# A change to a kernel

A Trainium2 kernel in raw Bass. Each change is traced through the code before it is run; then its result is given, and at the end why.

## The inputs

From the reference program:

~~~python
kernel_name = 'mk_sandwich_d1_jaxref_r8_70da3d'
~~~

The reference program's inputs, by name, type and shape:

~~~text
L0_attn_x: float32 [4, 512, 256]
L0_attn_Wqkv: float32 [256, 768]
L0_attn_Wlr: float32 [256, 12]
L0_attn_Wm: float32 [256, 4]
L0_attn_bm: float32 [4]
L0_attn_Ws: float32 [256, 4]
L0_attn_bs: float32 [4]
L0_attn_Wo: float32 [256, 256]
L0_attn_w0: float32 [4, 64, 64]
L0_attn_w1: float32 [4, 64, 64]
L0_attn_w2: float32 [4, 64, 64]
L0_attn_o_norm_g: float32 [64]
L0_attn_qk_scale: float32 [256, 2]
L0_attn_qk_offset: float32 [256, 2]
L0_ffn_proj1: float32 [1024, 256]
L0_ffn_proj1_bias: float32 [1024]
L0_ffn_proj2: float32 [256, 1024]
L0_ffn_proj2_bias: float32 [256]
L0_ffn_gate_w: float32 [256, 8]
~~~

## The kernel

This version passes the check below. Parts that the changes do not touch are left out, as marked.

~~~python
from contextlib import ExitStack
import numpy as np
import concourse.bass as bass
from concourse import mybir
F32 = mybir.dt.float32
ALU = mybir.AluOpType
ACT = mybir.ActivationFunctionType
AX = mybir.AxisListType
P = 128
BATCH, SEQ, DIM = 4, 512, 256
CHUNK = 128
CHUNKS = SEQ // CHUNK
HD = 64
NH = DIM // HD
KC = DIM // P
HID = 1024
HC = HID // P
NAH = 2
SMALL = 5 * NH
LN_EPS = 1e-5
BASE_LR = 0.01
BASE_LR_INV = float(BASE_LR + np.log(-np.expm1(-BASE_LR)))
SCALE = float(P) ** -0.5
NEG = -1.0e30
NS = [(4.0848, -6.8946, 2.927), (3.9505, -6.3029, 2.6377), (3.7418, -5.5913, 2.3037),
      (2.8769, -3.1427, 1.2046), (2.8366, -3.0525, 1.2012)]
NIT = len(NS)
GRAD_GAIN = 4.0
NS_F, NS_E, NS_S = [], [], 1.0
# ... lines 30 to 35 left out
    def __init__(self, sem, per_chunk):
        self.sem, self.per_chunk = sem, per_chunk
    def __call__(self, c, n):
        return self.sem, c * self.per_chunk + n
RISES = dict(
# ... lines 41 to 49 left out
    s_ps=4, masked=4, neg_max=4, prob=4, psum_r=4, pt_ps=4, pT=4, pv_ps=4, comb=4, ct_ps=4, cT=4,
    k_prev=1, v_prev=1, m_prev=1,
    wo_ps=4, wo_st=4, wo_mv=4, wo_var=4, wo_rstd=4, wo_n=4, x1=4,
    l2_st=4, l2_mv=4, l2_var=4, l2_rstd=4, xn2=4, nt_ps=4, xn2T=4, f1_ps=8, h=8,
    f2_ps=4, f2=4, f2_st=4, f2_mv=4, f2_var=4, f2_rstd=4, f2_n=4, outb=4,
    x_in=16, x_again=16, stored=64,
)
PROJ_A = [("LN1",), ("XT",), ("SM",)]
QKV = [("QK", b) for b in range(4)]
def update_slots():
    chain = [(kind, it) for it in range(NIT) for kind in ("TX", "NA", "NB", "NX")]
    macros = []
    for m in range(len(chain) + 4):
        slots = []
        for g in range(3):
            k = m - g
            if 0 <= k < len(chain):
                slots.append((chain[k][0], chain[k][1], g))
                if chain[k] == ("NX", NIT - 2):
                    slots.append(("NV", g))
            if k == len(chain):
                slots.append(("RN", g))
            if k == len(chain) + 1:
                slots.append(("WX", g))
        macros.append(slots)
    return macros
def merge(macros, filler):
    cost = {"S": .9, "PT": .3, "PV": .9, "CT": .15, "WO": .9, "NT": .15, "F1": 1.75, "F2": 3.5, "QK": 1.75,
            "VV": .9, "TR": .3, "XT": .6, "SM": .4}
    total = sum(cost.get(s[0], 0) for s in filler)
    out, k, done = [], 0, 0.0
    n = sum(len(m) for m in macros)
    at = 0
    for m in macros:
        for s in m:
            out.append(s)
            at += 1
            while k < len(filler) and done <= total * at / n:
                out.append(filler[k])
                done += cost.get(filler[k][0], 0)
                k += 1
    return out + filler[k:]
ATT = [("S", 0), ("S", 1), ("PT", 0), ("S", 2), ("PV", 0), ("PT", 1), ("S", 3), ("PV", 1), ("CT", 0), ("PT", 2)]
ATT_END = [("PV", 2), ("PT", 3), ("CT", 1), ("WO", 0), ("PV", 3), ("CT", 2), ("WON", 0), ("WO", 1), ("CT", 3),
           ("L2", 0), ("WON", 1), ("WO", 2), ("L2N", 0), ("L2", 1), ("WON", 2), ("WO", 3), ("NT", 0), ("L2N", 1), ("L2", 2),
           ("WON", 3), ("NT", 1), ("L2N", 2), ("L2", 3), ("PRV",)]
MLP_IN = [("NT", 2), ("L2N", 3), ("NT", 3)] + [("F1", n) for n in range(HC)]
MLP_OUT = [("F2", 0), ("F2", 1), ("F2N", 0), ("F2", 2), ("F2N", 1), ("F2", 3), ("F2N", 2), ("F2N", 3)]
def proj(b):
    return [("QK", b), ("VV", b), ("SI", b), ("NQ", b)]
RAW_T = [("TR", u) for u in range(4)]
TTT_T = [("TR", u) for u in range(4, 10)]
FORWARD = [("FW", 0), ("FE", 0), ("FW", 1), ("FE", 1), ("OUT", 0), ("OUT", 1), ("OE",)]
BODY = [("GB", 0), ("DH",), ("GB", 1), ("FW", 0), ("LN1",), ("EL", 0), ("FE", 0), ("XT",), ("ELB", 0), ("FW", 1), ("SM",),
        ("DW", 0), ("EL", 1), ("FE", 1), ("OUT", 0), ("ELB", 1), ("S", 0), ("OUT", 1), ("DW", 1), ("S", 1), ("MU", 0),
        ("OE",), ("SS", 0), ("MU", 1), ("PT", 0), ("SN", 0), ("SS", 1), ("MU", 2), ("OY",), ("S", 2), ("SN", 1), ("SS", 2), ("PT", 1), ("SN", 2)]
BODY += merge(update_slots(), [("S", 3), ("PV", 0), ("PT", 2), ("SP",), ("PV", 1), ("CT", 0), ("MS",)] + ATT_END + [("MM",)]
              + proj(0) + [("NT", 2), ("L2N", 3)] + proj(1) + [("NT", 3)] + [("F1", 0), ("F1", 1), ("F1", 2)]
              + proj(2) + [("F1", 3), ("F1", 4), ("F1", 5)] + proj(3) + [("F1", 6), ("F1", 7)] + RAW_T[:2] + [("F2", 0)]
              + RAW_T[2:] + [("F2", 1)] + TTT_T[:3] + [("F2N", 0), ("F2", 2), ("F2N", 1)] + TTT_T[3:] + [("MP",), ("F2", 3), ("F2N", 2), ("F2N", 3)])
FIRST = [("LN1",), ("XT",), ("SM",), ("SP",), ("MS",), ("MM",)] + proj(0) + proj(1) + proj(2) + proj(3) + RAW_T + TTT_T + [("MP",)]
LAST = [("FW", 0), ("FE", 0), ("FW", 1), ("S", 0), ("FE", 1), ("S", 1), ("OUT", 0), ("OUT", 1), ("OE",), ("PT", 0), ("OY",),
        ("S", 2), ("PV", 0), ("PT", 1), ("S", 3), ("PV", 1), ("CT", 0), ("PT", 2)] + ATT_END[:-1] + MLP_IN + MLP_OUT
WORK_BANKS = {"XT": 2, "SM": 1, "MM": 1, "QK": 1, "VV": 1, "TR": 1, "S": 1, "PT": 1, "PV": 1, "CT": 1, "WO": 1, "NT": 1,
              "F1": 1, "F2": 1}
UPDATE_BANKS = ("SS", "TX", "NB", "NX", "WX")
UPD0, UPD1, GRAM0, GRAM1 = 4, 5, 6, 7
def bank_plan(steps):
    plan, held, turn, upd_turn = {}, set(), 0, 0
    for step in steps:
        kind = step[0]
        if kind == "GB":
            held |= {2 * step[1], 2 * step[1] + 1}
# ... lines 123 to 143 left out
def layer_kernel(nc, x, Wqkv, Wlr, Wm, bm, Ws, bs, Wo, w0, w1, w2, o_norm_g, qk_scale, qk_offset,
                 proj1, proj1_bias, proj2, proj2_bias, out):
    with ExitStack() as ctx:
        def sb(name, *shape):
            return ctx.enter_context(nc.sbuf_tensor(name, [P, *shape], F32))
# ... lines 149 to 158 left out
        def sem(name):
            return ctx.enter_context(nc.semaphore(name))
        gram = ctx.enter_context(nc.psum_tensor("gram", [P, 2, 512], F32))
        upd = [ctx.enter_context(nc.psum_tensor(f"upd{n}", [P, 512], F32)) for n in range(2)]
        work = [ctx.enter_context(nc.psum_tensor(f"work{n}", [P, 2, 512], F32)) for n in range(2)]
        BANK = [work[0][:, 0, :], work[0][:, 1, :], work[1][:, 0, :], work[1][:, 1, :], upd[0][:, :], upd[1][:, :],
# ... lines 165 to 212 left out
        W = sb("W", 3, BATCH * 2, HD)
# ... lines 214 to 221 left out
        M = sb("M", 3, 8, HD)
# ... lines 223 to 227 left out
        X = sb("X", 3, 8, HD)
        XT = sb("XT", 3, 8, HD)
        A = sb("A", 3, 8, HD)
        B = sb("B", 3, 8, HD)
# ... lines 232 to 279 left out
        S = {name: Signal(sem("s_" + name), n) for name, n in RISES.items()}
# ... lines 281 to 290 left out
        MISC = 16 * 7
        def wait_apart(eng, *waits):
            waits = [(sem_, n if isinstance(n, int) else eng.to_reg(n)) for sem_, n in filter(None, waits)]
            eng.wait_ge(consts, 1)
            for sem_, n in waits:
                eng.wait_ge(sem_, n)
        def bcast(ap, n):
            return ap.unsqueeze(len(ap.shape)).to_broadcast([*ap.shape, n])
        def rows(c):
            return x[:, bass.ts(c, CHUNK), :].rearrange("b p d -> p b d")
# ... lines 301 to 332 left out
            def free(bank, signal, c, n, covered_by=()):
                last = owner.get(bank)
                owner[bank] = (signal, c, n)
                return None if last is None or last[0] in covered_by else S[last[0]](*last[1:])
            def take(bank, signal, c, n, covered_by=()):
                last = free(bank, signal, c, n, covered_by)
                if last is not None:
                    pe.wait_ge(*last)
                return BANK[bank]
            def all_read_out(c):
                for name in ("el", "dh", "mom", "gT", "y", "masked", "pT", "comb", "cT", "wo_n", "xn2T", "h", "f2", "ss",
                             "XT", "A", "B", "X"):
                    pe.wait_ge(*S[name](c, 0))
                for name in ("xnT", "small", "mm", "qk_raw", "v_raw", "att_T", "ttt_T", "WT", "W1D"):
                    pe.wait_ge(*S[name](c + 1, 0))
                owner.clear()
            def XT_(bank, c):
                pe.wait_ge(*S["xn"](c, 1))
                for k in range(KC):
                    ps = take(bank[k], "xnT", c, k + 1)
                    for b in range(BATCH):
                        mm_ = pe.transpose(ps[:, b * P:(b + 1) * P], xn[:, b, k * P:(k + 1) * P], ident[:, :])
                    mm_.then_inc(S["xT_ps"].sem, 1)
            def SM(bank, c):
                pe.wait_ge(ld_small, 48)
                ps = take(bank[0], "small", c, 1)
                pe.wait_ge(*S["xnT"](c, 2))
                for b in range(BATCH):
                    for k in range(KC):
                        mm_ = pe.matmul(ps[:, b * SMALL:(b + 1) * SMALL], xnT[:, k, b * P:(b + 1) * P], wsmall[:, k, :],
                                        start=(k == 0), stop=(k == KC - 1))
                mm_.then_inc(S["small_ps"].sem, 1)
            def MM(bank, c):
                ps = BANK[bank[0]]
                wait_apart(pe, free(bank[0], "mm", c, 1), S["ms"](c, 1))
                for i in range(2):
                    mm_ = pe.matmul(ps[64 * i:64 * i + 64, 0:8], ones_avg[:, :],
                                    ms[:, :, 2 * i:2 * i + 2], start=True, stop=True)
                mm_.then_inc(S["mm_ps"].sem, 1)
            def QK(bank, c, b):
                pe.wait_ge(ld_qkv, 16)
                ps = take(bank[0], "qk_raw", c, b + 1)
                pe.wait_ge(*S["xnT"](c, 2))
                for k in range(KC):
                    mm_ = pe.matmul(ps, xnT[:, k, b * P:(b + 1) * P], wqkv[:, k, 0:512], start=(k == 0), stop=(k == KC - 1))
                mm_.then_inc(S["qk_ps"].sem, 1)
            def VV(bank, c, b):
                ps = take(bank[0], "v_raw", c, b + 1)
                for k in range(KC):
                    mm_ = pe.matmul(ps[:, 0:256], xnT[:, k, b * P:(b + 1) * P], wqkv[:, k, 512:768],
                                    start=(k == 0), stop=(k == KC - 1))
                mm_.then_inc(S["v_ps"].sem, 1)
# ... lines 385 to 400 left out
            def GB(c, bp):
                wait_apart(pe, free(2 * bp, "el", c, bp + 1), free(2 * bp + 1, "el", c, bp + 1))
                for y_ in range(2):
                    for j in range(2):
                        b = 2 * bp + y_
                        mm_ = pe.matmul(BANK[2 * bp + y_][:, j * 256:(j + 1) * 256], tttT[:, 1, j, b, :], WT02[:, b, j, :, :, :],
                                        start=True, stop=True)
                mm_.then_inc(S["gba_ps"].sem, 1)
            def DH(c):
                wait_apart(pe, free(GRAM0, "dh", c, 1, ("A", "dh")), free(GRAM1, "dh", c, 1))
                for b in range(BATCH):
                    for j in range(2):
                        at = ((b % 2) * 2 + j) * P
                        mm_ = pe.matmul(BANK[GRAM0 + b // 2][:, at:at + P], tttT[:, 2, j, b, :], W1D[:, b, j, :, :],
                                        start=True, stop=True)
                mm_.then_inc(S["dh_ps"].sem, 1)
# ... lines 417 to 453 left out
            def SS(bank, c, g):
                ps = take(bank[0], "ss", c, g + 1)
                pe.wait_ge(*S["mom_ss"](c, g + 1))
                pe.matmul(ps[:, 0:8], ones_blk[:, :], m_ss[:, g, :], start=True, stop=True).then_inc(S["ss_ps"].sem, 1)
            def TX(bank, c, it, g):
                ps = take(bank[0], "XT", c, 3 * it + g + 1, ("X",) if it else ())
                if it == 0:
                    pe.wait_ge(*S["x0"](c, g + 1))
                else:
                    pe.wait_ge(*S["X"](c, 3 * (it - 1) + g + 1))
                for b in range(BATCH):
                    mm_ = pe.transpose(ps[:, b * P:(b + 1) * P], X[:, g, 2 * b:2 * b + 2, :], ident[:, :])
                mm_.then_inc(S["xt_ps"].sem, 1)
            def NA(c, it, g):
                wait_apart(pe, free(GRAM0, "A", c, 3 * it + g + 1, ("mom", "A")), free(GRAM1, "A", c, 3 * it + g + 1),
                           S["XT"](c, 3 * it + g + 1))
                for b in range(BATCH):
                    for i, j in ((0, 0), (1, 1), (0, 1), (1, 0)):
                        half_ = XT[64 * j:64 * j + 64, g, 2 * b + i, :]
                        mm_ = pe.matmul(BANK[GRAM0 + j][64 * i:64 * i + 64, b * HD:(b + 1) * HD], half_, half_,
                                        start=True, stop=True)
                mm_.then_inc(S["a_ps"].sem, 1)
            def NB(bank, c, it, g):
                ps = BANK[bank[0]]
                wait_apart(pe, free(bank[0], "B", c, 3 * it + g + 1), S["A"](c, 3 * it + g + 1))
                for slot in range(8):
                    for i in range(2):
                        a = A[64 * i:64 * i + 64, g, slot, :]
                        mm_ = pe.matmul(ps[64 * i:64 * i + 64, slot * HD:(slot + 1) * HD], a, a, start=True, stop=True)
                mm_.then_inc(S["b_ps"].sem, 1)
            def NX(bank, c, it, g):
                ps = BANK[bank[0]]
                wait_apart(pe, free(bank[0], "X", c, 3 * it + g + 1, ("B",)), S["B"](c, 3 * it + g + 1))
                for slot in range(8):
                    for i in range(2):
                        mm_ = pe.matmul(ps[64 * i:64 * i + 64, slot * HD:(slot + 1) * HD], B[64 * i:64 * i + 64, g, slot, :],
                                        X[64 * i:64 * i + 64, g, slot, :], start=True, stop=True)
                mm_.then_inc(S["x_ps"].sem, 1)
            def WX(bank, c, g):
                ps = take(bank[0], "WT", c, g + 1)
                pe.wait_ge(*S["W"](c, g + 1))
                for b in range(BATCH):
                    mm_ = pe.transpose(ps[:, b * P:(b + 1) * P], W[:, g, 2 * b:2 * b + 2, :], ident[:, :])
                mm_.then_inc(S["w_ps"].sem, 1)
            def SC(bank, c, b):
                ps = take(bank[0], "masked", c, b + 1)
                if b == 0:
                    pe.wait_ge(*S["att_T"](c + 1, 0))
                    pe.wait_ge(*S["k_prev"](c, 0))
                for hd in range(NAH):
                    mm_ = pe.matmul(ps[:, hd * 256:(hd + 1) * 256], aqT[:, hd, b, :], akT[:, hd, b, :, :], start=True, stop=True)
                mm_.then_inc(S["s_ps"].sem, 1)
            def PT(bank, c, b):
                ps = take(bank[0], "pT", c, b + 1)
                pe.wait_ge(*S["prob"](c, b + 1))
                for n in range(4):
                    mm_ = pe.transpose(ps[:, n * P:(n + 1) * P], prob[:, b % 2, n // 2, (n % 2) * P:(n % 2 + 1) * P], ident[:, :])
                mm_.then_inc(S["pt_ps"].sem, 1)
# ... lines 512 to 521 left out
            def CT(bank, c, b):
                ps = take(bank[0], "cT", c, b + 1, ("comb",))
                pe.wait_ge(*S["comb"](c, b + 1))
                for k in range(KC):
                    mm_ = pe.transpose(ps[:, k * P:(k + 1) * P], comb[:, b, k * P:(k + 1) * P], ident[:, :])
                mm_.then_inc(S["ct_ps"].sem, 1)
            def WO(bank, c, b):
                pe.wait_ge(ld_wo, 16)
                ps = take(bank[0], "wo_n", c, b + 1, ("cT",))
                pe.wait_ge(*S["cT"](c, b + 1))
                for k in range(KC):
                    mm_ = pe.matmul(ps[:, 0:DIM], cT[:, b % 2, k, :], wo[:, k, :], start=(k == 0), stop=(k == KC - 1))
                mm_.then_inc(S["wo_ps"].sem, 1)
            def NT(bank, c, b):
                ps = take(bank[0], "xn2T", c, b + 1)
                pe.wait_ge(*S["xn2"](c, b + 1))
                for k in range(KC):
                    mm_ = pe.transpose(ps[:, k * P:(k + 1) * P], xn2[:, b, k * P:(k + 1) * P], ident[:, :])
                mm_.then_inc(S["nt_ps"].sem, 1)
            def F1(bank, c, n):
                ps = take(bank[0], "h", c, n + 1, ("xn2T",) if n == 0 else ())
                if n == 0:
                    pe.wait_ge(*S["xn2T"](c, 4))
                for k in range(KC):
                    mm_ = pe.matmul(ps, p1T[:, k, n * P:(n + 1) * P], xn2T[:, k, :], start=(k == 0), stop=(k == KC - 1))
                mm_.then_inc(S["f1_ps"].sem, 1)
            def F2(bank, c, b):
                ps = take(bank[0], "f2", c, b + 1, ("h",) if b == 0 else ())
                if b == 0:
                    pe.wait_ge(*S["h"](c, 8))
                for n in range(HC):
                    mm_ = pe.matmul(ps[:, 0:DIM], h[:, n, b * P:(b + 1) * P], p2T[:, n, :], start=(n == 0), stop=(n == HC - 1))
                mm_.then_inc(S["f2_ps"].sem, 1)
# ... lines 555 to 557 left out
            def run(steps, c):
                plan = bank_plan(steps)
                for step in steps:
                    kind, *arg = step
                    bank = [plan[step]] if step in plan else []
                    if kind in of_next:
                        of_next[kind](*bank, c + 1, *arg)
                    elif kind in of_this:
                        of_this[kind](*bank, c, *arg)
# ... lines 567 to 594 left out
        def _(act):
            def copy(dst, src):
                return act.activation(dst, src, ACT.Copy)
            def XT_(bank, c):
                for k in range(KC):
                    act.wait_ge(*S["xT_ps"](c, k + 1))
                    if k == 0:
                        act.wait_ge(*S["v_ps"](c, 0))
                    copy(xnT[:, k, :], BANK[bank[k]]).then_inc(S["xnT"].sem, 1)
            def SP(c):
                act.wait_ge(*S["lr_neg"](c, 1))
                act.activation(lr_exp[:, :, :], lr_neg[:, :, :], ACT.Exp).then_inc(S["lr_exp"].sem, 1)
                act.wait_ge(*S["lr_exp"](c, 1))
                act.activation(lr_log[:, :, :], lr_exp[:, :, :], ACT.Ln, bias=1.0).then_inc(S["lr_log"].sem, 1)
            def MS(c):
                act.preload_act_table_set("gelu_and_others")
                act.wait_ge(*S["small"](c, 1))
                act.activation(ms_t[:, :, :], small[:, :, 12:20], ACT.Tanh, scale=0.5).then_inc(S["ms_tanh"].sem, 1)
            def QK(bank, c, b):
                act.wait_ge(*S["qk_ps"](c, b + 1))
                act.wait_ge(*S["tr_ps"](c, 0))
                act.wait_ge(*S["silu"](c, 0))
                copy(raw[:, b, 0:512], BANK[bank[0]]).then_inc(S["qk_raw"].sem, 1)
            def SI(c, b):
                act.wait_ge(*S["v_raw"](c, b + 1))
                act.wait_ge(*S["qk_raw"](c, b + 1))
                act.wait_ge(*S["klv"](c, 0))
                act.wait_ge(*S["tr_ps"](c, 0))
                act.activation(silu[:, b, 0:512], raw[:, b, 0:512], ACT.Tanh, scale=0.5)
                act.activation(silu[:, b, 512:768].rearrange("p (j r d) -> p r j d", j=2, r=2),
                               raw[:, b, 512:768].rearrange("p (r j d) -> p r j d", j=2, r=2), ACT.Tanh, scale=0.5)\
                    .then_inc(S["sig"].sem, 1)
            def TR(bank, c, u):
# ... lines 628 to 638 left out
                act.activation(dst, ps.rearrange("p (b t) -> p b t", b=BATCH), ACT.Identity,
                               bias=qk_of[:, hd, kind:kind + 1], scale=qk_sc[:, hd, kind:kind + 1]).then_inc(S["att_T"].sem, 1)
            def GB(c, bp):
                act.wait_ge(*S["gba_ps"](c, bp + 1))
                act.wait_ge(*S["dgba"](c, 0))
                act.wait_ge(*S["one_t"](c, 0))
                gba = work[bp][:, :, :].rearrange("p y (j k e) -> p (y j) k e", j=2, k=2)[:, :, 0, :]
                act.activation(gba_t[:, bp, :, :].rearrange("p (s e) d -> p s (e d)", e=2), gba, ACT.Tanh, scale=0.5).then_inc(S["gba_tanh"].sem, 1)
            def DH(c):
                act.wait_ge(*S["dh_ps"](c, 1))
                act.wait_ge(*S["dhbm"](c, 0))
                for bp in range(2):
                    for j in range(2):
                        last = copy(dh[:, bp, :, :, j, :], gram[:, bp, :].rearrange("p (y j r d) -> p y j r d", y=2, j=2, r=2)[:, :, j, :, :])
                last.then_inc(S["dh"].sem, 1)
            def FW(c, bp):
                act.wait_ge(*S["fw_ps"](c, bp + 1))
                act.wait_ge(*S["fw_silu"](c, 0))
                act.activation(fw_t[:, bp, :], upd[0][:, :], ACT.Tanh, scale=0.5).then_inc(S["fw_tanh"].sem, 1)
            def OE(c):
                act.wait_ge(*S["out_ps"](c, 2))
                for bp in range(2):
                    last = act.activation(out_sq[:, bp, :, :], work[1][:, bp, :].rearrange("p (s d) -> p s d", d=HD), ACT.Square)
                last.then_inc(S["out_sq"].sem, 1)
            def MU(c, g):
                act.wait_ge(*S["mom"](c, g + 1))
                act.activation(m_sq[:, g, :, :], M[:, g, :, :], ACT.Square).then_inc(S["mom_sq"].sem, 1)
            def TX(bank, c, it, g):
                act.wait_ge(*S["xt_ps"](c, 3 * it + g + 1))
                copy(XT[:, g, :, :], BANK[bank[0]].rearrange("p (s d) -> p s d", d=HD)).then_inc(S["XT"].sem, 1)
            def NA(c, it, g):
                act.wait_ge(*S["a_ps"](c, 3 * it + g + 1))
                if it:
                    act.wait_ge(*S["B"](c, 3 * (it - 1) + g + 1))
                copy(A[:, g, :, :].rearrange("p (b j) d -> p j b d", j=2),
                     gram[:, :, 0:256].rearrange("p j (b d) -> p j b d", d=HD)).then_inc(S["A"].sem, 1)
            def RN(c, g):
                act.wait_ge(*S["X"](c, 3 * (NIT - 1) + g + 1))
                act.activation(u_sq[:, g, :, :], U[:, g, :, :], ACT.Square).then_inc(S["u_sq"].sem, 1)
            def WX(bank, c, g):
                act.wait_ge(*S["w_ps"](c, g + 1))
                ps = BANK[bank[0]].rearrange("p (b j d) -> p b j d", b=BATCH, j=2)
# ... lines 681 to 696 left out
            def SC(c, b):
# ... lines 698 to 708 left out
                last.then_inc(S["prob"].sem, 1)
            def PT(bank, c, b):
                act.wait_ge(*S["pt_ps"](c, b + 1))
                if b >= 2:
                    act.wait_ge(*S["pv_ps"](c, b - 1))
                copy(pT[:, b % 2, :, :, :].rearrange("p h n t -> p (h n t)"), BANK[bank[0]]).then_inc(S["pT"].sem, 1)
            def CT(bank, c, b):
                act.wait_ge(*S["ct_ps"](c, b + 1))
                if b >= 2:
                    act.wait_ge(*S["wo_ps"](c, b - 1))
                copy(cT[:, b % 2, :, :].rearrange("p k t -> p (k t)"), BANK[bank[0]][:, 0:256]).then_inc(S["cT"].sem, 1)
            def NT(bank, c, b):
                act.wait_ge(*S["nt_ps"](c, b + 1))
                copy(xn2T[:, :, b * P:(b + 1) * P], BANK[bank[0]][:, 0:256].rearrange("p (k t) -> p k t", k=KC))\
                    .then_inc(S["xn2T"].sem, 1)
            def F1(bank, c, n):
                act.wait_ge(*S["f1_ps"](c, n + 1))
                if n == 0:
                    act.wait_ge(*S["f2_ps"](c, 0))
                act.activation(h[:, n, :], BANK[bank[0]], ACT.Gelu, bias=b1[:, n:n + 1]).then_inc(S["h"].sem, 1)
# ... lines 729 to 731 left out
            READS = ("XT", "QK", "TR", "WX", "TX", "PT", "CT", "NT", "F1")
            def run(steps, c):
                plan = bank_plan(steps)
                for step in steps:
                    kind, *arg = step
                    bank = [plan[step]] if kind in READS else []
                    if kind in of_next:
                        of_next[kind](*bank, c + 1, *arg)
                    elif kind in of_this:
                        of_this[kind](*bank, c, *arg)
# ... lines 742 to 769 left out
        def _(dve):
            def stt(out_, in0, scalar, in1, op0, op1):
                return dve.scalar_tensor_tensor(out=out_, in0=in0, scalar=scalar, in1=in1, op0=op0, op1=op1)
            def LN1(c):
                dve.wait_ge(*S["x_in"](c, 16))
                dve.wait_ge(*S["xT_ps"](c, 0))
                for b in range(BATCH):
                    last = dve.bn_stats(st1[:, b, :], x_in[:, b, :])
                last.then_inc(S["ln1_stats"].sem, 1)
                wait_apart(dve, S["ln1_stats"](c, 1))
                for b in range(BATCH):
                    last = dve.bn_aggr(mv1[:, b, :], st1[:, b, :])
                last.then_inc(S["ln1_mv"].sem, 1)
                dve.wait_ge(*S["ln1_rstd"](c, 1))
                for b in range(BATCH):
                    last = dve.tensor_scalar(xn[:, b, :], x_in[:, b, :], mv1[:, b, 0:1], rstd1[:, b:b + 1],
                                             ALU.subtract, ALU.mult)
                last.then_inc(S["xn"].sem, 1)
            def SM(bank, c):
                dve.wait_ge(*S["small_ps"](c, 1))
                dve.wait_ge(*S["ms"](c, 0))
                dve.wait_ge(*S["lr"](c, 0))
                dve.tensor_tensor(small[:, :, :], BANK[bank[0]][:, 0:BATCH * SMALL].rearrange("p (b n) -> p b n", b=BATCH),
                                  small_bias[:, :].unsqueeze(1).to_broadcast([P, BATCH, SMALL]), ALU.add)\
                    .then_inc(S["small"].sem, 1)
                dve.wait_ge(*S["small"](c, 1))
                z = small[:, :, 0:12]
                stt(lr_neg[:, :, :], z, -1.0, z, ALU.mult, ALU.min).then_inc(S["lr_neg"].sem, 1)
            def SP(c):
                dve.wait_ge(*S["lr_log"](c, 1))
                dve.wait_ge(*S["klv"](c, 0))
                stt(lr[:, :, :], small[:, :, 0:12], 0.0, lr_log[:, :, :], ALU.max, ALU.add).then_inc(S["lr"].sem, 1)
            def MS(c):
                dve.wait_ge(*S["ms_tanh"](c, 1))
                dve.wait_ge(*S["out_f"](c, 0))
                dve.wait_ge(*S["mm_ps"](c, 0))
                dve.tensor_scalar(ms[:, :, 0:4], ms_t[:, :, 0:4], 1.0, None, ALU.add)
                stt(ms[:, :, 4:8], ms_t[:, :, 4:8], 1.0, small[:, :, 16:20], ALU.add, ALU.mult).then_inc(S["ms"].sem, 1)
            def MM(bank, c):
                dve.wait_ge(*S["mm_ps"](c, 1))
                dve.wait_ge(*S["decayed"](c, 0))
                dve.tensor_copy(mm[:, :], BANK[bank[0]][:, 0:8]).then_inc(S["mm"].sem, 1)
            def VV(bank, c, b):
                dve.wait_ge(*S["v_ps"](c, b + 1))
                dve.wait_ge(*S["v_prev"](c, 0))
                dve.tensor_copy(raw[:, b, 512:768], BANK[bank[0]][:, 0:256]).then_inc(S["v_raw"].sem, 1)
            def SI(c, b):
                dve.wait_ge(*S["sig"](c, b + 1))
                dve.wait_ge(*S["klv"](c, 0))
                dve.wait_ge(*S["tr_ps"](c, 0))
                stt(silu[:, b, 0:512], silu[:, b, 0:512], 1.0, raw[:, b, 0:512], ALU.add, ALU.mult)
                th = silu[:, b, 512:768].rearrange("p (j r d) -> p j r d", j=2, r=2)
                val = raw[:, b, 512:768].rearrange("p (r j d) -> p j r d", j=2, r=2)
                for j in range(2):
                    last = stt(th[:, j, :, :], th[:, j, :, :], 1.0, val[:, j, :, :], ALU.add, ALU.mult)
                last.then_inc(S["silu"].sem, 1)
            def NQ(c, b):
                dve.wait_ge(*S["sq"](c, b + 1))
                dve.tensor_reduce(ssq[:, b, :], sq[:, b % 2, :].rearrange("p (h d) -> p h d", d=HD), AX.X, ALU.add)\
                    .then_inc(S["ssq"].sem, 1)
                dve.wait_ge(*S["nq"](c, b + 1))
                dve.tensor_scalar(nqe[:, b, :], nq[:, b, :], 2.0e-5, None, ALU.add).then_inc(S["nq_eps"].sem, 1)
                dve.wait_ge(*S["nq_eps"](c, b + 1))
                dve.reciprocal(rq[:, b, :], nqe[:, b, :]).then_inc(S["rq"].sem, 1)
            def TR(bank, c, u):
                ps = BANK[bank[0]]
                if u < 4:
                    return
                kind, j = divmod(u - 4, 2)
                dve.wait_ge(*S["tr_ps"](c, u + 1))
                if u == 4:
                    dve.wait_ge(*S["fw_ps"](c, 0))
                    dve.wait_ge(*S["gba_ps"](c, 0))
                    dve.wait_ge(*S["dh_ps"](c, 0))
                dve.tensor_copy(tttT[:, kind, j, :, :].rearrange("p b t -> p (b t)"), ps).then_inc(S["ttt_T"].sem, 1)
            def EL(c, bp):
                both = work[bp][:, :, :].rearrange("p y (j k e) -> p (y j) k e", j=2, k=2)
                gba, hbm = both[:, :, 0, :], both[:, :, 1, :]
                def pairs(t):
                    return t.rearrange("p (s e) d -> p s (e d)", e=2)
# ... lines 850 to 859 left out
                stt(pairs(gms[:, bp, :, :]), pairs(sg[:, bp, :, :]), -0.5, gba, ALU.mult, ALU.add).then_inc(S["el"].sem, 1)
            def ELB(c, bp):
                dve.wait_ge(*S["one_t"](c, bp + 1))
                dve.wait_ge(*S["el"](c, bp + 1))
                stt(dsig[:, bp, :, :], gms[:, bp, :, :], 1.0, one_t[:, bp, :, :], ALU.add, ALU.mult).then_inc(S["dsig"].sem, 1)
                dve.wait_ge(*S["dsig"](c, bp + 1))
                dve.tensor_tensor(dgba[:, bp, :, :], dxh[:, bp, :, :], dsig[:, bp, :, :], ALU.mult).then_inc(S["dgba"].sem, 1)
            def FE(c, bp):
                dve.wait_ge(*S["fw_tanh"](c, bp + 1))
                stt(fw_s[:, bp, :], fw_t[:, bp, :], 1.0, upd[0][:, :], ALU.add, ALU.mult).then_inc(S["fw_silu"].sem, 1)
                dve.wait_ge(*S["fw_silu"](c, bp + 1))
                dve.wait_ge(*S["out_ps"](c, 0))
                dve.tensor_tensor(gT[:, bp, :, :].rearrange("p s t -> p (s t)"), fw_s[:, bp, :], upd[1][:, :], ALU.mult)\
                    .then_inc(S["gT"].sem, 1)
            def OE(c):
                dve.wait_ge(*S["out_sq"](c, 1))
                dve.tensor_reduce(out_ms[:, :, :].rearrange("p b h -> p (b h)"),
                                  out_sq[:, :, :, :].rearrange("p r s d -> p (r s) d"), AX.X, ALU.add)\
                    .then_inc(S["out_ms"].sem, 1)
            def OY(c):
                dve.wait_ge(*S["out_f"](c, 1))
                dve.wait_ge(*S["ssq"](c, 4))
                for bp in range(2):
                    last = dve.tensor_tensor(y[:, 2 * bp:2 * bp + 2, :, :].rearrange("p y h d -> p (y h) d"),
                                             work[1][:, bp, :].rearrange("p (s d) -> p s d", d=HD),
                                             bcast(out_f[:, 2 * bp:2 * bp + 2, :].rearrange("p y h -> p (y h)"), HD), ALU.mult)
                last.then_inc(S["y"].sem, 1)
            def MU(c, g):
                bank = (GRAM0, GRAM1, 0)[g]
                dve.wait_ge(*S["dw_ps"](c, g + 1))
                dve.wait_ge(*S["decayed"](c + 1, 0))
                dve.tensor_tensor(M[:, g, :, :], BANK[bank].rearrange("p (s d) -> p s d", d=HD), decayed[:, g, :, :], ALU.add)\
                    .then_inc(S["mom"].sem, 1)
            def SS(bank, c, g):
                ps = BANK[bank[0]]
                dve.wait_ge(*S["ss_ps"](c, g + 1))
                dve.tensor_copy(ss[:, g, :], ps[:, 0:8]).then_inc(S["ss"].sem, 1)
            def MR(c, g):
                dve.wait_ge(*S["mom_sq"](c, g + 1))
                dve.tensor_reduce(m_ss[:, g, :], m_sq[:, g, :, :], AX.X, ALU.add).then_inc(S["mom_ss"].sem, 1)
            def SN(c, g):
                dve.wait_ge(*S["fro"](c, g + 1))
                dve.tensor_scalar(fro_e[:, g, :], fro[:, g, :], GRAD_GAIN * 1e-7, None, ALU.add).then_inc(S["fro_eps"].sem, 1)
                dve.wait_ge(*S["fro_eps"](c, g + 1))
                dve.reciprocal(rfro[:, g, :], fro_e[:, g, :]).then_inc(S["rfro"].sem, 1)
                dve.wait_ge(*S["rfro"](c, g + 1))
                dve.wait_ge(*S["x_ps"](c, 0))
                dve.tensor_tensor(X[:, g, :, :], M[:, g, :, :], bcast(rfro[:, g, :], HD), ALU.mult).then_inc(S["x0"].sem, 1)
            def NB(bank, c, it, g):
                ps = BANK[bank[0]].rearrange("p (s d) -> p s d", d=HD)
                dve.wait_ge(*S["b_ps"](c, 3 * it + g + 1))
                if it:
                    dve.wait_ge(*S["x_ps"](c, 3 * (it - 1) + g + 1))
                stt(B[:, g, :, :], ps, NS_F[it], A[:, g, :, :], ALU.mult, ALU.add).then_inc(S["B"].sem, 1)
            def NX(bank, c, it, g):
                ps = BANK[bank[0]].rearrange("p (s d) -> p s d", d=HD)
                dve.wait_ge(*S["x_ps"](c, 3 * it + g + 1))
                if it < NIT - 1:
                    stt(X[:, g, :, :], ps, NS_E[it], X[:, g, :, :], ALU.mult, ALU.add).then_inc(S["X"].sem, 1)
                else:
                    dve.wait_ge(*S["V"](c, g + 1))
                    stt(U[:, g, :, :], ps, NS_E[it] * NS_S, V[:, g, :, :], ALU.mult, ALU.add).then_inc(S["X"].sem, 1)
            def NV(c, g):
                dve.wait_ge(*S["X"](c, 3 * (NIT - 2) + g + 1))
                stt(V[:, g, :, :], X[:, g, :, :], NS_S, W[:, g, :, :], ALU.mult, ALU.add).then_inc(S["V"].sem, 1)
            def RN(c, g):
                dve.wait_ge(*S["u_sq"](c, g + 1))
                dve.tensor_reduce(u_ss[:, g, :], u_sq[:, g, :, :], AX.X, ALU.add).then_inc(S["u_ss"].sem, 1)
                dve.wait_ge(*S["u_n"](c, g + 1))
                dve.tensor_scalar(u_e[:, g, :], u_n[:, g, :], 1e-5, None, ALU.add).then_inc(S["u_eps"].sem, 1)
                dve.wait_ge(*S["u_eps"](c, g + 1))
                dve.reciprocal(u_r[:, g, :], u_e[:, g, :]).then_inc(S["u_r"].sem, 1)
                dve.wait_ge(*S["u_r"](c, g + 1))
                dve.tensor_tensor(u_f[:, g, :], u_r[:, g, :], row_norm[:, g, :], ALU.mult).then_inc(S["u_f"].sem, 1)
                dve.wait_ge(*S["u_f"](c, g + 1))
                dve.tensor_tensor(W[:, g, :, :], U[:, g, :, :], bcast(u_f[:, g, :], HD), ALU.mult).then_inc(S["W"].sem, 1)
            def SC(bank, c, b):
                ps = BANK[bank[0]]
                wait_apart(dve, S["s_ps"](c, b + 1), S["pt_ps"](c, max(b - 1, 0)), S["m_prev"](c, 0))
                for hd in range(NAH):
                    last = dve.tensor_tensor_reduce(masked[:, b % 2, hd, :], ps[:, hd * 256:(hd + 1) * 256], mask[:, :], 1.0,
                                                    -3.0e38, ALU.add, ALU.max, smax[:, b, hd:hd + 1])
                last.then_inc(S["masked"].sem, 1)
                dve.wait_ge(*S["masked"](c, b + 1))
                dve.tensor_scalar(nmax[:, b, :], smax[:, b, :], -SCALE, None, ALU.mult).then_inc(S["neg_max"].sem, 1)
            def PT(c, b):
                dve.wait_ge(*S["prob"](c, b + 1))
                dve.wait_ge(*S["comb"](c, 0))
                dve.reciprocal(rsums[:, b, :], psums[:, b, :]).then_inc(S["psum_r"].sem, 1)
            def PV(bank, c, b):
                ps = BANK[bank[0]]
                dve.wait_ge(*S["pv_ps"](c, b + 1))
# ... lines 952 to 959 left out
            def WO(bank, c, b):
                wo_ps[b] = ps = BANK[bank[0]]
                dve.wait_ge(*S["wo_ps"](c, b + 1))
                dve.bn_stats(st2[:, b, :], ps[:, 0:DIM]).then_inc(S["wo_st"].sem, 1)
                wait_apart(dve, S["wo_st"](c, b + 1))
                dve.bn_aggr(mv2[:, b, :], st2[:, b, :]).then_inc(S["wo_mv"].sem, 1)
            def WON(c, b):
                dve.wait_ge(*S["wo_rstd"](c, b + 1))
                if b == 0:
                    dve.wait_ge(*S["stored"](c, 0))
                dve.tensor_scalar(wo_n[:, b, :], wo_ps[b][:, 0:DIM], mv2[:, b, 0:1], rstd2[:, b:b + 1], ALU.subtract, ALU.mult)\
                    .then_inc(S["wo_n"].sem, 1)
            def L2(c, b):
                dve.wait_ge(*S["x1"](c, b + 1))
                dve.bn_stats(st3[:, b, :], x1[:, b, :]).then_inc(S["l2_st"].sem, 1)
                wait_apart(dve, S["l2_st"](c, b + 1))
                dve.bn_aggr(mv3[:, b, :], st3[:, b, :]).then_inc(S["l2_mv"].sem, 1)
            def L2N(c, b):
                dve.wait_ge(*S["l2_rstd"](c, b + 1))
                dve.wait_ge(*S["nt_ps"](c, 0))
                dve.tensor_scalar(xn2[:, b, :], x1[:, b, :], mv3[:, b, 0:1], rstd3[:, b:b + 1], ALU.subtract, ALU.mult)\
                    .then_inc(S["xn2"].sem, 1)
            def F2(bank, c, b):
                ps = BANK[bank[0]]
                dve.wait_ge(*S["f2_ps"](c, b + 1))
                dve.tensor_tensor(f2[:, b, :], ps[:, 0:DIM], b2[:, :], ALU.add).then_inc(S["f2"].sem, 1)
                dve.wait_ge(*S["f2"](c, b + 1))
                dve.bn_stats(st4[:, b, :], f2[:, b, :]).then_inc(S["f2_st"].sem, 1)
                wait_apart(dve, S["f2_st"](c, b + 1))
                dve.bn_aggr(mv4[:, b, :], st4[:, b, :]).then_inc(S["f2_mv"].sem, 1)
            def F2N(c, b):
                dve.wait_ge(*S["f2_rstd"](c, b + 1))
                dve.wait_ge(*S["outb"](c, 0))
                dve.tensor_scalar(f2_n[:, b, :], f2[:, b, :], mv4[:, b, 0:1], rstd4[:, b:b + 1], ALU.subtract, ALU.mult)\
                    .then_inc(S["f2_n"].sem, 1)
            def MUR(c, g):
                MU(c, g)
                MR(c, g)
            of_next = {"LN1": LN1, "SM": SM, "SP": SP, "MS": MS, "MM": MM, "VV": VV, "SI": SI, "NQ": NQ, "TR": TR}
            of_this = {"EL": EL, "ELB": ELB, "FE": FE, "OE": OE, "OY": OY, "MU": MUR, "SS": SS, "SN": SN, "NB": NB, "NX": NX,
                       "NV": NV, "RN": RN, "S": SC, "PT": PT, "PV": PV, "WO": WO, "WON": WON, "L2": L2, "L2N": L2N, "F2": F2,
                       "F2N": F2N}
            READS = ("SM", "MM", "VV", "TR", "SS", "NB", "NX", "S", "PV", "WO", "F2")
            def run(steps, c):
                plan = bank_plan(steps)
                for step in steps:
                    kind, *arg = step
                    bank = [plan[step]] if kind in READS else []
                    if kind in of_next:
                        of_next[kind](*bank, c + 1, *arg)
                    elif kind in of_this:
                        of_this[kind](*bank, c, *arg)
# ... lines 1012 to 1028 left out
        def _(pool):
            def tt(out_, in0, in1, op=ALU.mult):
                return pool.tensor_tensor(out_, in0, in1, op)
            def rsqrt(c, n, mv, var, rstd, ready, mid, done, sl):
                wait_apart(pool, S[ready](c, n))
                pool.tensor_scalar(var[:, sl], mv[:, sl, 1], LN_EPS, None, ALU.add).then_inc(S[mid].sem, 1)
                pool.wait_ge(*S[mid](c, n))
                k = sl.stop - sl.start
                tt(rstd[:, sl], var[:, sl], neg_half[:, 0:k], ALU.pow).then_inc(S[done].sem, 1)
            def LN1(c):
                rsqrt(c, 1, mv1, var1, rstd1, "ln1_mv", "ln1_var", "ln1_rstd", slice(0, BATCH))
            def MP(c):
                pool.wait_ge(*S["mm"](c, 1))
                pool.wait_ge(*S["mom"](c, 0))
                pool.wait_ge(*S["X"](c, 0))
                for g in range(3):
                    tt(decayed[:, g, :, :], M[:, g, :, :], bcast(mm[:, :], HD)).then_inc(S["decayed"].sem, 1)
            def SI(c, b):
                pool.wait_ge(*S["silu"](c, b + 1))
                if b >= 2:
                    pool.wait_ge(*S["ssq"](c, b - 1))
                if b == 0:
                    pool.wait_ge(*S["comb"](c, 0))
                tt(sq[:, b % 2, :], silu[:, b, 0:512], silu[:, b, 0:512]).then_inc(S["sq"].sem, 1)
            def NQ(c, b):
                pool.wait_ge(*S["ssq"](c, b + 1))
                tt(nq[:, b, :], ssq[:, b, :], half[:, 0:8], ALU.pow).then_inc(S["nq"].sem, 1)
                pool.wait_ge(*S["rq"](c, b + 1))
                tt(qn[:, b, 0:512].rearrange("p (h d) -> p h d", d=HD), silu[:, b, 0:512].rearrange("p (h d) -> p h d", d=HD),
                   bcast(rq[:, b, :], HD)).then_inc(S["qn"].sem, 1)
                pool.wait_ge(*S["qn"](c, b + 1))
                pool.wait_ge(*S["lr"](c, 1))
                pool.wait_ge(*S["dw_ps"](c, 0))
                rates = lr[:, b, :].rearrange("p (h i) -> p h i", i=3)
                kk = qn[:, b, 256:512].rearrange("p (h d) -> p h d", d=HD)
                tt(kl0[:, b, :, :], kk, bcast(rates[:, :, 0], HD))
                tt(kl2[:, b, :, :], kk, bcast(rates[:, :, 2], HD))
                tt(vl1[:, b, :, :].rearrange("p (j r) d -> p j r d", j=2),
                   silu[:, b, 512:768].rearrange("p (j r d) -> p j r d", j=2, r=2),
                   bcast(rates[:, :, 1].rearrange("p (r j) -> p j r", j=2), HD))\
                    .then_inc(S["klv"].sem, 1)
            def EL(c, bp):
                wait_apart(pool, S["gba_tanh"](c, bp + 1), S["dsig"](c, 0))
                pool.tensor_scalar(one_t[:, bp, :, :], gba_t[:, bp, :, :], 1.0, None, ALU.add).then_inc(S["one_t"].sem, 1)
                pool.wait_ge(*S["sg"](c, bp + 1))
                pool.wait_ge(*S["dh"](c, 1))
                tt(dhbm[:, bp, :, :], dh[:, bp, :, :, :, :].rearrange("p y r j d -> p (y r j) d"), sg[:, bp, :, :])\
                    .then_inc(S["dhbm"].sem, 1)
            def OE(c):
                wait_apart(pool, S["out_ms"](c, 1))
                pool.tensor_scalar(out_v[:, :, :], out_ms[:, :, :], 1.0 / HD, 4 * 1e-5, ALU.mult, ALU.add)\
                    .then_inc(S["out_var"].sem, 1)
                pool.wait_ge(*S["out_var"](c, 1))
                tt(out_rs[:, :, :].rearrange("p b h -> p (b h)"), out_v[:, :, :].rearrange("p b h -> p (b h)"),
                   neg_half[:, 0:16], ALU.pow).then_inc(S["out_rs"].sem, 1)
                pool.wait_ge(*S["out_rs"](c, 1))
                tt(out_f[:, :, :], out_rs[:, :, :], ms[:, :, 4:8]).then_inc(S["out_f"].sem, 1)
            def OY(c):
                pool.wait_ge(*S["y"](c, 1))
                pool.wait_ge(*S["comb"](c, 0))
                tt(yg[:, :, :, :].rearrange("p b h d -> p (b h) d"), y[:, :, :, :].rearrange("p b h d -> p (b h) d"),
                   g_half[:, :].unsqueeze(1).to_broadcast([P, 16, HD])).then_inc(S["yg"].sem, 1)
            def SS(c, g):
                pool.wait_ge(*S["ss"](c, g + 1))
                tt(fro[:, g, :], ss[:, g, :], half[:, 0:8], ALU.pow).then_inc(S["fro"].sem, 1)
            def RN(c, g):
                pool.wait_ge(*S["u_ss"](c, g + 1))
                tt(u_n[:, g, :], u_ss[:, g, :], half[:, 0:8], ALU.pow).then_inc(S["u_n"].sem, 1)
            def PRV(c):
                wait_apart(pool, S["s_ps"](c, 4))
                pool.tensor_copy(akT[:, :, :, 0, :].rearrange("p h b t -> p (h b) t"),
                                 akT[:, :, :, 1, :].rearrange("p h b t -> p (h b) t")).then_inc(S["k_prev"].sem, 1)
                wait_apart(pool, S["pv_ps"](c, 4))
                pool.tensor_copy(v_prev[:, :, :], raw[:, :, 512:768]).then_inc(S["v_prev"].sem, 1)
                wait_apart(pool, S["masked"](c, 4))
                pool.tensor_copy(mask[:, 0:P], mask_prev[:, :]).then_inc(S["m_prev"].sem, 1)
            def WO(c, b):
                rsqrt(c, b + 1, mv2, var2, rstd2, "wo_mv", "wo_var", "wo_rstd", slice(b, b + 1))
            def WON(c, b):
                pool.wait_ge(*S["wo_n"](c, b + 1))
                if b == 0:
                    pool.wait_ge(*S["x_again"](c, 16))
                tt(x1[:, b, :], wo_n[:, b, :], x1[:, b, :], ALU.add).then_inc(S["x1"].sem, 1)
            def L2(c, b):
                rsqrt(c, b + 1, mv3, var3, rstd3, "l2_mv", "l2_var", "l2_rstd", slice(b, b + 1))
            def F2(c, b):
                rsqrt(c, b + 1, mv4, var4, rstd4, "f2_mv", "f2_var", "f2_rstd", slice(b, b + 1))
            def F2N(c, b):
                pool.wait_ge(*S["f2_n"](c, b + 1))
                tt(outb[:, b, :], f2_n[:, b, :], x1[:, b, :], ALU.add).then_inc(S["outb"].sem, 1)
            of_next = {"LN1": LN1, "MP": MP, "SI": SI, "NQ": NQ}
            of_this = {"EL": EL, "OE": OE, "OY": OY, "SS": SS, "RN": RN, "PRV": PRV, "WO": WO, "WON": WON,
                       "L2": L2, "F2": F2, "F2N": F2N}
            def run(steps, c):
                for kind, *arg in steps:
                    if kind in of_next:
                        of_next[kind](c + 1, *arg)
                    elif kind in of_this:
                        of_this[kind](c, *arg)
            for t, v in ((ident, 0.0), (ones_blk, 0.0), (ones_avg, 0.5 / CHUNK), (half, 0.5), (neg_half, -0.5),
                         (mask_prev, 0.0), (mask, 0.0)):
                last = pool.memset(t[:, :], v)
            pool.memset(small_bias[:, 0:12], BASE_LR_INV)
# ... lines 1132 to 1158 left out
_INS = ['L0_attn_x', 'L0_attn_Wqkv', 'L0_attn_Wlr', 'L0_attn_Wm', 'L0_attn_bm', 'L0_attn_Ws', 'L0_attn_bs', 'L0_attn_Wo',
        'L0_attn_w0', 'L0_attn_w1', 'L0_attn_w2', 'L0_attn_o_norm_g', 'L0_attn_qk_scale', 'L0_attn_qk_offset',
        'L0_ffn_proj1', 'L0_ffn_proj1_bias', 'L0_ffn_proj2', 'L0_ffn_proj2_bias']
def kernel(**inputs):
# ... lines 1163 to 1166 left out
    for name in _INS:
        a = np.ascontiguousarray(inputs[name])
        arrays[f"in_{name}_dram"] = a
        args.append(nc.dram_tensor(f"in_{name}_dram", a.shape, mybir.dt.from_np(a.dtype), kind="ExternalInput").ap())
    args.append(nc.dram_tensor("out_0_dram", (BATCH, SEQ, DIM), F32, kind="ExternalOutput").ap())
# ... lines 1172 to 1175 left out
~~~

## The check

Each version is built for the chip and then run in the instruction-level simulator with its race detector on. The run must end, and the outputs must be finite and agree with the reference within bounds. A version can fail by a data race, a semaphore race, a deadlock, NaN or inf, wrong values, a read of memory that it has not written, or a refusal by the build. The simulator fills memory that was never written with NaN and refuses most reads of bytes that still belong to an earlier tile.

## Change 1, to the kernel above

~~~diff
--- before.py
+++ after.py
@@ -59,7 +59,7 @@
 def update_slots():
     chain = [(kind, it) for it in range(NIT) for kind in ("TX", "NA", "NB", "NX")]
     macros = []
-    for m in range(len(chain) + 4):
+    for m in range(len(chain) + 2):
         slots = []
         for g in range(3):
             k = m - g
@@ -67,10 +67,6 @@
                 slots.append((chain[k][0], chain[k][1], g))
                 if chain[k] == ("NX", NIT - 2):
                     slots.append(("NV", g))
-            if k == len(chain):
-                slots.append(("RN", g))
-            if k == len(chain) + 1:
-                slots.append(("WX", g))
         macros.append(slots)
     return macros
 def merge(macros, filler):
@@ -96,18 +92,19 @@
 MLP_IN = [("NT", 2), ("L2N", 3), ("NT", 3)] + [("F1", n) for n in range(HC)]
 MLP_OUT = [("F2", 0), ("F2", 1), ("F2N", 0), ("F2", 2), ("F2N", 1), ("F2", 3), ("F2N", 2), ("F2N", 3)]
 def proj(b):
-    return [("QK", b), ("VV", b), ("SI", b), ("NQ", b)]
+    return [("QK", b), ("VV", b), ("SI", b), ("NQ", b), ("NR", b), ("KL", b)]
 RAW_T = [("TR", u) for u in range(4)]
 TTT_T = [("TR", u) for u in range(4, 10)]
-FORWARD = [("FW", 0), ("FE", 0), ("FW", 1), ("FE", 1), ("OUT", 0), ("OUT", 1), ("OE",)]
-BODY = [("GB", 0), ("DH",), ("GB", 1), ("FW", 0), ("LN1",), ("EL", 0), ("FE", 0), ("XT",), ("ELB", 0), ("FW", 1), ("SM",),
-        ("DW", 0), ("EL", 1), ("FE", 1), ("OUT", 0), ("ELB", 1), ("S", 0), ("OUT", 1), ("DW", 1), ("S", 1), ("MU", 0),
-        ("OE",), ("SS", 0), ("MU", 1), ("PT", 0), ("SN", 0), ("SS", 1), ("MU", 2), ("OY",), ("S", 2), ("SN", 1), ("SS", 2), ("PT", 1), ("SN", 2)]
-BODY += merge(update_slots(), [("S", 3), ("PV", 0), ("PT", 2), ("SP",), ("PV", 1), ("CT", 0), ("MS",)] + ATT_END + [("MM",)]
+BODY = [("GB", 0), ("DH",), ("GB", 1), ("FW", 0), ("LN1",), ("EL", 0), ("LNX",), ("FW", 1), ("FE", 0), ("XT",), ("ELB", 0), ("SM",), ("FE", 1), ("S", 0),
+        ("DW", 0), ("EL", 1), ("OUT", 0), ("ELB", 1), ("OUT", 1), ("S", 1), ("DW", 1), ("MU", 0), ("S", 2), ("OE",), ("MU", 1), ("MR", 0),
+        ("PT", 0), ("SS", 0), ("MU", 2), ("MR", 1), ("PT", 1), ("PV", 0), ("SS", 1), ("SN", 0), ("MR", 2), ("SP",), ("SS", 2), ("OY",), ("S", 3), ("SN", 1),
+        ("PT", 2), ("SN", 2)]
+BODY += merge(update_slots(), [("PV", 1), ("CT", 0), ("MS",)] + ATT_END + [("MM",)]
               + proj(0) + [("NT", 2), ("L2N", 3)] + proj(1) + [("NT", 3)] + [("F1", 0), ("F1", 1), ("F1", 2)]
               + proj(2) + [("F1", 3), ("F1", 4), ("F1", 5)] + proj(3) + [("F1", 6), ("F1", 7)] + RAW_T[:2] + [("F2", 0)]
-              + RAW_T[2:] + [("F2", 1)] + TTT_T[:3] + [("F2N", 0), ("F2", 2), ("F2N", 1)] + TTT_T[3:] + [("MP",), ("F2", 3), ("F2N", 2), ("F2N", 3)])
-FIRST = [("LN1",), ("XT",), ("SM",), ("SP",), ("MS",), ("MM",)] + proj(0) + proj(1) + proj(2) + proj(3) + RAW_T + TTT_T + [("MP",)]
+              + RAW_T[2:] + [("F2", 1)] + TTT_T[:3] + [("F2N", 0), ("F2N", 1)] + TTT_T[3:])
+BODY += [("RN", 0), ("RM", 0), ("WX", 0), ("RN", 1), ("F2", 2), ("RN", 2), ("RM", 1), ("WX", 1), ("F2", 3), ("RM", 2), ("WX", 2), ("MP",), ("F2N", 2), ("F2N", 3)]
+FIRST = [("LN1",), ("LNX",), ("XT",), ("SM",), ("SP",), ("MS",), ("MM",)] + proj(0) + proj(1) + proj(2) + proj(3) + RAW_T + TTT_T + [("MP",)]
 LAST = [("FW", 0), ("FE", 0), ("FW", 1), ("S", 0), ("FE", 1), ("S", 1), ("OUT", 0), ("OUT", 1), ("OE",), ("PT", 0), ("OY",),
         ("S", 2), ("PV", 0), ("PT", 1), ("S", 3), ("PV", 1), ("CT", 0), ("PT", 2)] + ATT_END[:-1] + MLP_IN + MLP_OUT
 WORK_BANKS = {"XT": 2, "SM": 1, "MM": 1, "QK": 1, "VV": 1, "TR": 1, "S": 1, "PT": 1, "PV": 1, "CT": 1, "WO": 1, "NT": 1,
@@ -780,6 +777,7 @@
                 for b in range(BATCH):
                     last = dve.bn_aggr(mv1[:, b, :], st1[:, b, :])
                 last.then_inc(S["ln1_mv"].sem, 1)
+            def LNX(c):
                 dve.wait_ge(*S["ln1_rstd"](c, 1))
                 for b in range(BATCH):
                     last = dve.tensor_scalar(xn[:, b, :], x_in[:, b, :], mv1[:, b, 0:1], rstd1[:, b:b + 1],
@@ -827,6 +825,7 @@
                 dve.wait_ge(*S["sq"](c, b + 1))
                 dve.tensor_reduce(ssq[:, b, :], sq[:, b % 2, :].rearrange("p (h d) -> p h d", d=HD), AX.X, ALU.add)\
                     .then_inc(S["ssq"].sem, 1)
+            def NR(c, b):
                 dve.wait_ge(*S["nq"](c, b + 1))
                 dve.tensor_scalar(nqe[:, b, :], nq[:, b, :], 2.0e-5, None, ALU.add).then_inc(S["nq_eps"].sem, 1)
                 dve.wait_ge(*S["nq_eps"](c, b + 1))
@@ -925,6 +924,7 @@
             def RN(c, g):
                 dve.wait_ge(*S["u_sq"](c, g + 1))
                 dve.tensor_reduce(u_ss[:, g, :], u_sq[:, g, :, :], AX.X, ALU.add).then_inc(S["u_ss"].sem, 1)
+            def RM(c, g):
                 dve.wait_ge(*S["u_n"](c, g + 1))
                 dve.tensor_scalar(u_e[:, g, :], u_n[:, g, :], 1e-5, None, ALU.add).then_inc(S["u_eps"].sem, 1)
                 dve.wait_ge(*S["u_eps"](c, g + 1))
@@ -992,11 +992,8 @@
                 dve.wait_ge(*S["outb"](c, 0))
                 dve.tensor_scalar(f2_n[:, b, :], f2[:, b, :], mv4[:, b, 0:1], rstd4[:, b:b + 1], ALU.subtract, ALU.mult)\
                     .then_inc(S["f2_n"].sem, 1)
-            def MUR(c, g):
-                MU(c, g)
-                MR(c, g)
-            of_next = {"LN1": LN1, "SM": SM, "SP": SP, "MS": MS, "MM": MM, "VV": VV, "SI": SI, "NQ": NQ, "TR": TR}
-            of_this = {"EL": EL, "ELB": ELB, "FE": FE, "OE": OE, "OY": OY, "MU": MUR, "SS": SS, "SN": SN, "NB": NB, "NX": NX,
+            of_next = {"LN1": LN1, "SM": SM, "SP": SP, "MS": MS, "MM": MM, "VV": VV, "SI": SI, "NQ": NQ, "NR": NR, "TR": TR, "LNX": LNX}
+            of_this = {"EL": EL, "ELB": ELB, "FE": FE, "OE": OE, "OY": OY, "MU": MU, "MR": MR, "RM": RM, "SS": SS, "SN": SN, "NB": NB, "NX": NX,
                        "NV": NV, "RN": RN, "S": SC, "PT": PT, "PV": PV, "WO": WO, "WON": WON, "L2": L2, "L2N": L2N, "F2": F2,
                        "F2N": F2N}
             READS = ("SM", "MM", "VV", "TR", "SS", "NB", "NX", "S", "PV", "WO", "F2")
@@ -1053,9 +1050,11 @@
             def NQ(c, b):
                 pool.wait_ge(*S["ssq"](c, b + 1))
                 tt(nq[:, b, :], ssq[:, b, :], half[:, 0:8], ALU.pow).then_inc(S["nq"].sem, 1)
+            def NR(c, b):
                 pool.wait_ge(*S["rq"](c, b + 1))
                 tt(qn[:, b, 0:512].rearrange("p (h d) -> p h d", d=HD), silu[:, b, 0:512].rearrange("p (h d) -> p h d", d=HD),
                    bcast(rq[:, b, :], HD)).then_inc(S["qn"].sem, 1)
+            def KL(c, b):
                 pool.wait_ge(*S["qn"](c, b + 1))
                 pool.wait_ge(*S["lr"](c, 1))
                 pool.wait_ge(*S["dw_ps"](c, 0))
@@ -1116,7 +1115,7 @@
             def F2N(c, b):
                 pool.wait_ge(*S["f2_n"](c, b + 1))
                 tt(outb[:, b, :], f2_n[:, b, :], x1[:, b, :], ALU.add).then_inc(S["outb"].sem, 1)
-            of_next = {"LN1": LN1, "MP": MP, "SI": SI, "NQ": NQ}
+            of_next = {"LN1": LN1, "MP": MP, "SI": SI, "NQ": NQ, "NR": NR, "KL": KL}
             of_this = {"EL": EL, "OE": OE, "OY": OY, "SS": SS, "RN": RN, "PRV": PRV, "WO": WO, "WON": WON,
                        "L2": L2, "F2": F2, "F2N": F2N}
             def run(steps, c):
~~~

### Trace

1. Diff, hunk by hunk.
 - `update_slots`: the macro count drops from `len(chain) + 4` to `+ 2`, and RN and WX leave the macros.
 - `proj(b)` gains `("NR", b)` and `("KL", b)`. `FORWARD` is deleted.
 - `BODY` is reordered: LNX after EL 0, FW 1 before FE 0, S 0 before DW 0, S 2 right after MU 0 and before PT 0, MR as its own step, S 3 and PV 0 ahead of the merge. A tail of RN/RM/WX, F2 2, F2 3, MP is appended.
 - `FIRST` gains LNX.
 - DVE: LN1 splits into LN1/LNX, NQ into NQ/NR, RN into RN/RM, and MUR into MU and MR. The dictionaries follow.
 - Pool: NQ splits into NQ/NR/KL.
 No shape, semaphore count or buffer changes.

2. Macro count. The chain has 5 × 4 = 20 entries and the largest g is 2, so the last needed m is 19 + 2 = 21. `range(22)` gives 0..21, so NX of iteration 4 is emitted for g = 2. NV is emitted at k = 15. Nothing is lost.

3. Do the split steps run once, in the right engine and chunk? DVE `of_next` has NR and LNX; `of_this` has MU, MR, RM. Pool `of_next` has NR and KL. In `proj`, DVE sees VV, SI, NQ, NR, and Pool sees SI, NQ, NR, KL, the old internal order. An unlisted kind is skipped by the printed `run` functions. FIRST has LNX before XT. Every increment still occurs once; each split leaves its waits with its instructions. Closed.

4. LNX. DVE runs LN1, EL 0, LNX; Pool runs LN1, then EL 0. `ln1_rstd` comes from Pool LN1, which needs only `ln1_mv`, raised before DVE EL 0. XT on PE waits `S["xn"](c, 1)`. Could EL 0 on DVE block Pool LN1? Pool LN1 precedes Pool EL 0, so no.

5. FW 1 before FE 0. DVE FE 0 comes after LNX and waits `fw_tanh` 1, raised by ACT FW 0. PE FW 1 writes UPD0/UPD1 again; its body is left out. ACT FW 1 then waits `fw_ps` 2. If PE FW 1 waits for gT 1, that comes from DVE FE 0, whose inputs do not need FW 1. SM, FE 1 and S 0 on DVE follow FE 0, while XT and SM on PE follow FW 1. No cycle here.

6. Tail. ACT order is RN 0, WX 0, RN 1, RN 2, WX 1, WX 2. WX 0 needs `w_ps` 1, from PE WX 0, from W 1, from DVE RM 0, from Pool RN 0, from DVE RN 0, from ACT RN 0: a chain without a return edge. DVE RN 1, F2 2, RN 2, RM 1 meets Pool RN 1, F2 2, RN 2; Pool F2 2 needs `f2_mv` 3, issued by DVE before RN 2. Both move forward. MP waits `X(c + 1, 0)`, met once DVE NX has issued all 15 rises. Closed.

7. MU/MR/SS/SN. PE SS g waits `mom_ss` g + 1 from DVE MR g. In the list MR 0 precedes SS 0, MR 1 precedes SS 1, MR 2 precedes SS 2, and SN g follows SS g. ACT MU 0 needs `mom` 1 only. Taken by themselves these close.

8. S 2 ahead of PT 0. DVE SC waits `S["pt_ps"](c, max(b - 1, 0))`.
 - b = 0: threshold 4c. b = 1: threshold 4c + 0.
 - b = 2: threshold 4c + 1, which is PT 0 of this chunk finished on PE.
 - b = 3: threshold 4c + 2, PT 1; the new order has PT 1 before S 3.
 The wait protects `masked[:, b % 2]` reuse. In the old BODY, as in ATT and LAST, PT 0 came before S 2. Now PE issues S 1, DW 1, S 2, PT 0, and DVE issues S 1, MU 0, S 2, MU 1, PT 0, MU 2, OY. So DVE S 2 is stuck until PE PT 0 finishes. Question: can PE PT 0 start while DVE is parked in S 2?

9. PT 0 has two waits: `prob(c, 1)` and the bank take, `take(bank[0], "pT", c, 1)`. `prob` 1 comes from ACT SC 0 after `masked` 1, from DVE S 0, before the stall. That wait is met. The take depends on the bank's last owner.
 - Banks 2 and 3: `work[1]` carries OUT 0 and OUT 1, read on DVE by OY ("y"). OY comes after S 2 on DVE.
 - Bank 0: MU 2 reads `(GRAM0, GRAM1, 0)[g]`, bank 0 for g = 2, whose products come from DW. MU 2 comes after S 2 on DVE.
 - Bank 1: the remaining work bank. If S 2 itself took bank 1, its owner is ("masked", c, 3), raised by DVE S 2.

10. Follow each. If PT 0 lands in bank 1 behind S 2, PE waits `masked` ≥ 4c + 3 while DVE waits `pt_ps` ≥ 4c + 1 before its masked instruction: a cycle. PT 0 in bank 0 behind DW waits for MU 2, queued behind S 2 on DVE: the same cycle. In bank 2 or 3 behind OUT it waits for OY, also behind S 2. If S 2 went instead into bank 0, 2 or 3, `s_ps` would itself wait on MU 2 or OY, again behind DVE S 2. GRAM0 and GRAM1 hold DW output.

11. Escape: only UPD0 or UPD1, last owned before this point by FW and read out by FE 1, would let PT 0 run. `bank_plan` and the DW and OUT bodies are partly left out. The printed lines separate `WORK_BANKS`, which lists S and PT, from `UPDATE_BANKS = ("SS", "TX", "NB", "NX", "WX")`, with `turn` and `upd_turn` as separate counters. That points to S and PT drawing from banks 0 to 3, but does not show it.

12. The old order under the same reading: S 0, S 1 and PT 0 share bank 1; PT 0 waits `masked` 4c + 2, whose DVE S 1 needs only `pt_ps` 4c. S 2 came after MU 2 and OY, with banks free again. So the old order is consistent with four work banks, and the new one breaks exactly the PT 0 before S 2 relation.

13. Weighing. Steps 2 to 7 close. Steps 8 to 10 give a wait cycle between PE PT 0 and DVE S 2 on every schedule if work steps use banks 0 to 3. The Trainium skill describes engine streams as separate, ordered through semaphores, so nothing else would release either wait. The forecast is a deadlock in the first BODY chunk; the remaining doubt is the unseen bank planner.

Verdict before the run: it deadlocks (chance of passing: 34 in 100).

### Result

The version deadlocked.

~~~text
DeadlockException: Deadlock detected!
simulate(): machine quiescent with 8 timeline(s) still parked — deadlock:
  Core 0: DVE waits for PE, PE waits for DVE.
  The program has branches, so an instruction said to be still to come may never run.
  Core 0: DVE is stuck at I-2845 (EventSemaphore, just before kernel.py:940): s_pt_ps (Sem190) is 0 and must be >= 1. PE I-550 (Matmult, kernel.py:507) would add 1, but comes 4 instructions after I-546, where PE is stuck; 7 more instructions would add to it.
  Core 0: PE is stuck at I-546 (EventSemaphore, just before kernel.py:507): s_masked (Sem186) is 2 and must be >= 3. DVE I-3952 (ISA, kernel.py:940) adds 1 on each pass of its loop, and DVE is stuck in that loop at I-2845; 7 more instructions would add to it.
  Core 0: SP is stuck at I-3928 (FusedRegOps, just before kernel.py:320): s_outb (Sem222) is 0 and must be >= 1. PL I-3789 (TensorTensor, kernel.py:1028) would add 1, but comes 92 instructions after I-3621, where PL is stuck; 7 more instructions would add to it.
  Core 0: ACT is stuck at I-2236 (EventSemaphore, just before kernel.py:704): s_neg_max (Sem187) is 2 and must be >= 3. DVE I-2810 (TensorScalarPtr, kernel.py:944) adds 1 on each pass of its loop, and DVE is stuck in that loop at I-2845; 7 more instructions would add to it.
  Core 0: PL is stuck at I-3621 (TensorScalarPtr, kernel.py:1078): s_out_ms (Sem151) is 0 and must be >= 1. DVE I-2851 (TensorReduce, kernel.py:875) would ad
~~~

## Trying a fix

Step 10's bank 1 case: DVE I-2845 is S 2 awaiting s_pt_ps 1, and PE I-546 is PT 0 awaiting S 2's s_masked 3. S 2 must follow PT 0. PV 0, likely reading yg, likewise precedes OY; it moves behind OY.

~~~diff
--- before.py
+++ after.py
@@ -97,6 +97,6 @@
 TTT_T = [("TR", u) for u in range(4, 10)]
 BODY = [("GB", 0), ("DH",), ("GB", 1), ("FW", 0), ("LN1",), ("EL", 0), ("LNX",), ("FW", 1), ("FE", 0), ("XT",), ("ELB", 0), ("SM",), ("FE", 1), ("S", 0),
-        ("DW", 0), ("EL", 1), ("OUT", 0), ("ELB", 1), ("OUT", 1), ("S", 1), ("DW", 1), ("MU", 0), ("S", 2), ("OE",), ("MU", 1), ("MR", 0),
-        ("PT", 0), ("SS", 0), ("MU", 2), ("MR", 1), ("PT", 1), ("PV", 0), ("SS", 1), ("SN", 0), ("MR", 2), ("SP",), ("SS", 2), ("OY",), ("S", 3), ("SN", 1),
+        ("DW", 0), ("EL", 1), ("OUT", 0), ("ELB", 1), ("OUT", 1), ("S", 1), ("DW", 1), ("MU", 0), ("OE",), ("MU", 1), ("MR", 0),
+        ("PT", 0), ("S", 2), ("SS", 0), ("MU", 2), ("MR", 1), ("PT", 1), ("SS", 1), ("SN", 0), ("MR", 2), ("SP",), ("SS", 2), ("OY",), ("PV", 0), ("S", 3), ("SN", 1),
         ("PT", 2), ("SN", 2)]
 BODY += merge(update_slots(), [("PV", 1), ("CT", 0), ("MS",)] + ATT_END + [("MM",)]
~~~

PT 0 now needs only prob 1 and earlier readouts, so it can raise pt_ps before DVE reaches S 2. DVE OY raises y before PV 0, so Pool OY can supply yg. PV 0 still precedes S 3 and PT 2, whose ACT copy waits pv_ps 1. The left-out bank planner may choose other banks for PV 0 and later steps, and the tail beyond the old deadlock is untested; those are the main risks. Chance of passing: 73 in 100.

The patched version passed the check.

The run passes with both moves made together: S 2 behind PT 0 breaks the reported cycle, and what is kept of the new order, tail included, holds; the patched version was not run on a chip. It cures the fault and gives up S 2 ahead of PT 0 and PV 0 ahead of OY. Moving PV 0 rests on a guess at the left-out `PV` body and was not tested alone; moving `("OY",)` ahead instead is untried. S 2 must follow PT 0 only under this bank plan: in a bank that nothing at or behind S 2 on DVE holds, PT 0 could have run. "Bank 1" is likewise inferred.

## Why change 1 failed

The rule comes from the code: a step whose buffer reuse waits for another step must not stand ahead of it and also own the bank that the other takes. Before the change, `("PT", 0)` stood before `("S", 2)`, so `SC` waited for work already ahead of it on PE. A chip would hang too: both are real semaphore waits, and the Trainium skill's hang guide lists unsatisfiable waits as a cause.

The trace in hindsight. The forecast was right. Steps 8 to 10 decided it, with their first case, PT 0 behind S 2 in one bank, the one met.

Step 11 is false in "only UPD0 or UPD1": MU 0 reads `GRAM0` and stands before S 2 on DVE, so that bank is not held by anything behind S 2 either. Step 12 is too narrow in "exactly the PT 0 before S 2 relation": the new order also puts PV 0 before OY, which no step examined.

Steps 9 to 12 rest on the partly unseen `bank_plan`. The bank number, including "share bank 1" in step 12, remains a guess; the message settles only that PT 0's bank was last owned by S 2. The failing run stopped before the tail of step 6; the patched version ran through it, and through the FW 1/FE 0 order of step 5.

To carry over. When a hand-ordered step list shared by several engines is reshuffled, check each slot-reuse wait, such as `pt_ps` for `masked[:, b % 2]`, against the bank owner recorded by `take`. A step that waits for another must not stand ahead of the readout that frees the other's bank, be that readout its own, as here, or that of a later step on the same engine.
